# A change to a kernel

A Trainium2 kernel in raw Bass. Each change is traced through the code before it is run; then its result is given, and at the end why.

## The inputs

From the reference program:

~~~python
kernel_name = 'mk_dlrm_tower_d1_rec_r8_7601f8'
~~~

The reference program's inputs, by name, type and shape:

~~~text
dense_ctx: float32 [1024, 16]
ids: int32 [1024, 39]
tbl_0: float32 [12500, 16]
tbl_1: float32 [12500, 16]
tbl_2: float32 [125000, 16]
tbl_3: float32 [125000, 16]
tbl_4: float32 [125000, 16]
tbl_5: float32 [1000, 16]
tbl_6: float32 [1250, 16]
tbl_7: float32 [12500, 16]
tbl_8: float32 [1000, 16]
tbl_9: float32 [125000, 16]
tbl_10: float32 [1250, 16]
tbl_11: float32 [12500, 16]
tbl_12: float32 [1250, 16]
tbl_13: float32 [12500, 16]
tbl_14: float32 [125000, 16]
tbl_15: float32 [12500, 16]
tbl_16: float32 [125000, 16]
tbl_17: float32 [1000, 16]
tbl_18: float32 [125000, 16]
tbl_19: float32 [1250, 16]
tbl_20: float32 [125000, 16]
tbl_21: float32 [1000, 16]
tbl_22: float32 [12500, 16]
tbl_23: float32 [125000, 16]
tbl_24: float32 [12500, 16]
tbl_25: float32 [1000, 16]
tbl_26: float32 [12500, 16]
tbl_27: float32 [1000, 16]
tbl_28: float32 [1250, 16]
tbl_29: float32 [12500, 16]
tbl_30: float32 [12500, 16]
tbl_31: float32 [1000, 16]
tbl_32: float32 [1250, 16]
tbl_33: float32 [1250, 16]
tbl_34: float32 [125000, 16]
tbl_35: float32 [1250, 16]
tbl_36: float32 [125000, 16]
tbl_37: float32 [1250, 16]
tbl_38: float32 [125000, 16]
W_top1: float32 [208, 512]
b_top1: float32 [512]
W_top2: float32 [512, 256]
b_top2: float32 [256]
W_top3: float32 [256, 1]
L0_rec_W0: float32 [1521, 128]
L0_rec_W1: float32 [2496, 128]
~~~

## The kernel

This version passes the check below. Lines that stand in the diff are not repeated here, as marked.

~~~python
from contextlib import ExitStack
import numpy as np
import concourse.bass as bass
from concourse import mybir
FIELDS, DIM, BATCH = 39, 16, 1024
HALF, WIDE = 64, 128
DENSE, TOP1, TOP2 = 16, 512, 256
P = 128
U = 512
S = U // DIM
UNITS = BATCH // S
RU = 4
ROUNDS = UNITS // RU
RS = RU * S
FB, FG = P // S, 10
EB = 6
CYC = 3
PAIR0 = FIELDS * CYC
NEAR, FAR = 4, 3
TILES0 = NEAR + FAR
HOP = 20
ROWS = FIELDS + HOP + CYC - 1
STORED = FB * FG
WRAPS = [(STORED, 0, 1, S, P), (STORED + FB - 1, 1, 5, 0, P), (STORED + 5 * FB - 1, 5, 6, 0, (ROWS - STORED - 5 * FB + 1) * S)]
GI, SI = 8, 5
GJ, TJ = 16, 4
DVE_LO = (2, 2, 2, 3)
POOL_LO = (2, 2, 1, 0)
SPLIT = tuple(a + b for a, b in zip(DVE_LO, POOL_LO))
PLAIN = tuple(SI - n for n in SPLIT)
REST = tuple(SI - n for n in DVE_LO)
DMAX, LMAX, SMAX, RMAX = max(DVE_LO), max(POOL_LO), max(SPLIT), max(REST)
NSPLIT, NPLAIN = sum(SPLIT), sum(PLAIN)
S_AT = [sum(SPLIT[:t]) for t in range(TJ)]
P_AT = [sum(PLAIN[:t]) for t in range(TJ)]
# ... lines 36 to 52 stand in the diff
    x_dram = nc.dram_tensor("x_dram", (UNITS, ROWS, U), f32, kind="Internal").ap()
    h_dram = nc.dram_tensor("h_dram", (UNITS, HALF, U), f32, kind="Internal").ap()
    X_UNIT, H_UNIT = ROWS * U, HALF * U
    with ExitStack() as ctx:
        def sb(name, shape, dtype=f32):
            return ctx.enter_context(nc.sbuf_tensor(name, shape, dtype))
        def ps(name, shape):
            return ctx.enter_context(nc.psum_tensor(name, shape, f32))
        def sem(name):
            return ctx.enter_context(nc.semaphore(name))
        w0_sb = sb("w0_sb", [PAIR0, TILES0, WIDE])
        w1_sb = sb("w1_sb", [P, NPLAIN, WIDE])
        w1_hi = sb("w1_hi", [P, NSPLIT, WIDE], f32r)
        w1_lo = sb("w1_lo", [P, NSPLIT, WIDE], f32r)
        wt1_sb = sb("wt1_sb", [P, 2, TOP1])
        wt2_sb = sb("wt2_sb", [P, M1, TOP2])
        wt3_sb = sb("wt3_sb", [P, M2])
        bt1_sb = sb("bt1_sb", [P, M1])
        bt2_sb = sb("bt2_sb", [P, M2])
        ids_sb = sb("ids_sb", [P, UNITS * FG], i32)
        base_sb = sb("base_sb", [P, FG], i32)
        emb = [sb(f"emb{q}", [P, FG, DIM]) for q in range(EB)]
        own = sb("own", [PAIR0, U])
        hop = sb("hop", [PAIR0, U])
        near = sb("near", [PAIR0, NEAR, U])
        feat_rep = [sb(f"feat_rep{k}", [P, SI, U]) for k in range(2)]
        hid_rep = [sb(f"hid_rep{k}", [P, TJ, U]) for k in range(2)]
        z0 = sb("z0", [PAIR0, TILES0, U])
        zr = [sb(f"zr{k}", [P, RMAX, U]) for k in range(ZR_BUFS)]
        z_hi = [sb(f"z_hi{k}", [P, SMAX, U], f32r) for k in range(HI_BUFS)]
        z_lo = [sb(f"z_lo{k}", [P, DMAX, U], f32r) for k in range(LO_BUFS)]
        z_plo = [sb(f"z_plo{k}", [P, LMAX, U], f32r) for k in range(PLO_BUFS)]
        act0 = [sb(f"act0_{k}", [P, U]) for k in range(2)]
        act1 = [sb(f"act1_{k}", [P, U]) for k in range(2)]
        low = sb("low", [P, BATCH])
        top0 = low[0:DIRECT_DENSE, :]
        y_sb = low[96:97, :]
# ... lines 90 to 105 stand in the diff
        w1_rounded = sem("w1_rounded")
        w1_parted = sem("w1_parted")
        gathered = [sem(f"gathered{q}") for q in range(EB)]
        x_stored = [sem(f"x_stored{q}") for q in range(EB)]
        near_in = sem("near_in")
        own_in = sem("own_in")
        hop_in = sem("hop_in")
        feat_in = [sem(f"feat_in{k}") for k in range(2)]
        hid_in = [sem(f"hid_in{k}") for k in range(2)]
        factor_moved = sem("factor_moved")
        z0_made = sem("z0_made")
        zs_made = sem("zs_made")
        zr_made = sem("zr_made")
        hi_made = sem("hi_made")
        phi_made = sem("phi_made")
        lo_made = sem("lo_made")
        plo_made = sem("plo_made")
        cur0_done = sem("cur0_done")
        zr_used = sem("zr_used")
        hi_used = sem("hi_used")
        lo_used = sem("lo_used")
        plo_used = sem("plo_used")
        act0_done = sem("act0_done")
        act1_done = sem("act1_done")
        h_stored = [sem(f"h_stored{k}") for k in range(2)]
        sum0_done = sem("sum0_done")
        sum1_done = sem("sum1_done")
        mlp_mm = sem("mlp_mm")
# ... lines 134 to 140 stand in the diff
            return sum(m % TJ in POOLED for m in range(n + 1))
        block = ctx.enter_context(nc.Block())
        @block.gpsimd
        def _(pool):
            def gather(k):
                u, g = divmod(k, FG)
                q = u % EB
                if u >= EB and g == 0:
                    pool.wait_ge(x_stored[q], stored(u - EB))
                nc.gpsimd.indirect_dma_start(
                    emb[q][:, g, :], None, table,
                    bass.IndirectOffsetOnAxis(ids_sb[:, k:k + 1], 0)).then_inc(gathered[q], 16)
            def make_plo(u, t):
                n, k = TJ * u + t, pooled(u, t)
                pool.wait_ge(phi_made, k + 1)
                if k >= PLO_BUFS:
                    pool.wait_ge(plo_used, k - PLO_BUFS + 1)
                nc.gpsimd.tensor_tensor(z_plo[k % PLO_BUFS][:, 0:POOL_LO[t], :], zr[n % ZR_BUFS][:, 0:POOL_LO[t], :],
                                        z_hi[n % HI_BUFS][:, DVE_LO[t]:SPLIT[t], :].bitcast(f32), ALU.subtract).then_inc(plo_made, 1)
            pool.wait_ge(rows_made, 1)
            for k in range(FIRST_UNITS * FG):
                gather(k)
            k = FIRST_UNITS * FG
            for u in range(UNITS):
                for t in range(TJ):
                    if t in POOLED:
                        make_plo(u, t)
                    for _ in range(POOL_GATHERS[t]):
                        if k < min(u + EB, UNITS) * FG:
                            gather(k)
                            k += 1
        @block.sync
        def _(sp):
            sp.dma_start(ids_sb[:], ids).then_inc(ids_in, 16)
# ... lines 175 to 180 stand in the diff
                q = u % EB
# ... lines 182 to 198 stand in the diff
                    [U, FIELDS], [U, CYC], [1, U]])).then_inc(hop_in, 16)
            def load_feat(u):
                if u == 1:
                    sp.wait_ge(w1_parted, 1)
                if u >= 2:
                    sp.wait_ge(zr_made, TJ * (u - 1))
                sp.dma_start(feat_rep[u % 2][:], bass.AP(x_dram.tensor, u * X_UNIT, [
                    [0, GJ], [SI * U, GI], [1, SI * U]])).then_inc(feat_in[u % 2], 16)
            def store_hidden(u):
                sp.wait_ge(act0_done, u + 1)
# ... lines 209 to 217 stand in the diff
                sp.dma_start(wt1_sb[0:HALF, 0, :], w_top1[0:HALF, :]).then_inc(mlp_in, 16)
                sp.dma_start(wt1_sb[:, 1, :], w_top1[HALF:HALF + P, :]).then_inc(mlp_in, 16)
                sp.dma_start(wt1_sb[HALF:DIRECT_DENSE, 0, :], w_top1[HALF + P:, :]).then_inc(mlp_in, 16)
                sp.dma_start(wt2_sb[:], w_top2.rearrange("(k p) m -> p k m", p=P)).then_inc(mlp_in, 16)
                sp.dma_start(wt3_sb[:], w_top3).then_inc(mlp_in, 16)
                sp.dma_start(bt1_sb[:], b_top1).then_inc(mlp_in, 16)
# ... lines 224 to 250 stand in the diff
            sp.wait_ge(y_stored, 16)
        @block.scalar
        def _(act):
            act.wait_ge(w1_in, 32)
# ... lines 255 to 269 stand in the diff
                if n >= HI_BUFS:
                    act.wait_ge(hi_used, n - HI_BUFS + 1)
                    act.wait_ge(plo_made, pooled_to(n - HI_BUFS))
                nc.scalar.activation(z_hi[n % HI_BUFS][:, 0:DVE_LO[t], :], zs[:, 0:DVE_LO[t], :], ACT.Copy).then_inc(hi_made, 1)
            def round_phi(u, t):
                n = TJ * u + t
                act.wait_ge(zr_made, n + 1)
                nc.scalar.activation(z_hi[n % HI_BUFS][:, DVE_LO[t]:SPLIT[t], :], zr[n % ZR_BUFS][:, 0:POOL_LO[t], :], ACT.Copy).then_inc(phi_made, 1)
# ... lines 278 to 296 stand in the diff
            def move(*f):
                move_factor(FACTOR_AT[f])
            def mlp1(r):
                act.wait_ge(mlp_mm, 3 * r + 1)
                for m in range(M1):
                    nc.scalar.activation(h1[:, m, :], mlp_ps[:, m, :], ACT.Relu, bias=bt1_sb[:, m:m + 1]).then_inc(mlp_act, 1)
            def mlp2(r):
                act.wait_ge(mlp_mm, 3 * r + 2)
                for m in range(M2):
                    nc.scalar.activation(h2[:, m, :], mlp_ps[:, m, :], ACT.Relu, bias=bt2_sb[:, m:m + 1]).then_inc(mlp_act, 1)
            def mlp3(r):
                act.wait_ge(mlp_mm, 3 * r + 3)
                nc.scalar.activation(y_sb[:, r * RS:(r + 1) * RS], mlp_ps[0:1, M2, :], ACT.Copy).then_inc(mlp_act, 1)
            def store_hidden(u):
# ... lines 311 to 347 stand in the diff
                    mlp1(r)
                elif r >= 0 and q == 2:
# ... lines 350 to 355 stand in the diff
                if u + 3 < UNITS:
# ... lines 357 to 362 stand in the diff
            mlp3(ROUNDS - 1)
        @block.vector
        def _(dve):
            dve.wait_ge(ids_in, 32)
            nc.vector.tensor_tensor(ids_sb[:].rearrange("p (u g) -> p u g", g=FG), ids_sb[:].rearrange("p (u g) -> p u g", g=FG),
                                    base_sb[:].unsqueeze(1).broadcast_to([P, UNITS, FG]), ALU.add).then_inc(rows_made, 1)
            dve.wait_ge(w0_in, 32)
# ... lines 370 to 402 stand in the diff
                if n >= LO_BUFS:
                    dve.wait_ge(lo_used, n - LO_BUFS + 1)
                nc.vector.tensor_tensor(z_lo[n % LO_BUFS][:, 0:DVE_LO[t], :], zs[:, 0:DVE_LO[t], :],
                                        z_hi[n % HI_BUFS][:, 0:DVE_LO[t], :].bitcast(f32), ALU.subtract).then_inc(lo_made, 1)
            def sum0(u):
                dve.wait_ge(act0_done, u + 1)
                nc.vector.tensor_reduce(top0[0:HALF, u * S:(u + 1) * S], act0[u % 2][0:HALF, :].rearrange("p (s d) -> p s d", d=DIM), AX.X, ALU.add).then_inc(sum0_done, 1)
# ... lines 410 to 422 stand in the diff
                make_products(u, 0)
                make_lo(u, 0)
                if ahead:
# ... lines 426 to 452 stand in the diff
            def pool_lo(u, t):
# ... lines 454 to 487 stand in the diff
                pe.wait_ge(sum1_done, RU * r + RU)
                if r:
                    pe.wait_ge(mlp_act, GROUPS * r)
                for m in range(M1):
                    for part, src in enumerate((top0, top1)):
                        last = nc.tensor.matmul(mlp_ps[:, m, :], wt1_sb[0:src.shape[0], part, m * P:(m + 1) * P],
                                                src[:, r * RS:(r + 1) * RS], start=part == 0, stop=part == 1)
                last.then_inc(mlp_mm, 1)
            def mlp2(r):
                pe.wait_ge(mlp_act, GROUPS * r + M1)
                for m in range(M2):
                    for k in range(M1):
                        last = nc.tensor.matmul(mlp_ps[:, m, :], wt2_sb[:, k, m * P:(m + 1) * P], h1[:, k, :],
                                                start=k == 0, stop=k == M1 - 1)
                last.then_inc(mlp_mm, 1)
            def mlp3(r):
                pe.wait_ge(mlp_act, GROUPS * r + M1 + M2)
                for k in range(M2):
                    last = nc.tensor.matmul(mlp_ps[0:1, M2, :], wt3_sb[:, k:k + 1], h2[:, k, :],
# ... lines 507 to 517 stand in the diff
                if r >= 0 and q == 1:
                    mlp1(r)
                elif r >= 0 and q == 2:
# ... lines 521 to 527 stand in the diff
            mlp2(ROUNDS - 1)
            mlp3(ROUNDS - 1)
def pair_rows():
    ij = np.full((FIELDS, CYC, TILES0), -1)
    ji = ij.copy()
    def pair(i, c, t, a, b, far):
        if far <= FIELDS // 2:
            ij[i, c, t] = a * FIELDS + b
            if far:
                ji[i, c, t] = b * FIELDS + a
    for i in range(FIELDS):
        for c in range(CYC):
            for t in range(NEAR):
                pair(i, c, t, i, (i + NEAR * c + t) % FIELDS, NEAR * c + t)
# ... lines 542 to 547 stand in the diff
    a = {k: np.asarray(v) for k, v in inputs.items()}
    tables = [a[f"tbl_{f}"] for f in range(FIELDS)]
    begin = np.cumsum([0] + [t.shape[0] for t in tables])[:FIELDS].astype(np.int32)
    fields = np.append(np.arange(FIELDS), 0)
    ids = a["ids"][:, fields].reshape(UNITS, S, FG, FB).transpose(3, 1, 0, 2).reshape(P, UNITS * FG)
    id_base = np.repeat(begin[fields].reshape(FG, FB).T, S, axis=0)
# ... lines 554 to 559 stand in the diff
    w1_split = np.concatenate([w1[:, t, :SPLIT[t]] for t in range(TJ)], 1)
# ... lines 561 to 567 stand in the diff
    }
    arrays = {k: np.ascontiguousarray(v) for k, v in arrays.items()}
    nc = bacc.Bacc("TRN2", target_bir_lowering=False, num_devices=1)
    aps = {k: nc.dram_tensor(k, v.shape, mybir.dt.from_np(v.dtype), kind="ExternalInput").ap() for k, v in arrays.items()}
    out = nc.dram_tensor("out", (BATCH, 1), mybir.dt.float32, kind="ExternalOutput").ap()
    tower(nc, out=out, **aps)
    r = run_bass_kernel_spmd(nc, [arrays], core_ids=[0])
    return r.results[0]["out"]
~~~

## The check

Each version is built for the chip and then run in the instruction-level simulator with its race detector on. The run must end, and the outputs must be finite and agree with the reference within bounds. A version can fail by a data race, a semaphore race, a deadlock, NaN or inf, wrong values, a read of memory that it has not written, or a refusal by the build. The simulator fills memory that was never written with NaN and refuses most reads of bytes that still belong to an earlier tile. The race detector takes semaphore waits and drains, with what follows from them, as order. Queue order serves between TensorE's matmuls and transposes, except in the row-tile case below; on another engine it does not order a compute instruction's write after an earlier compute instruction's read, whatever the distance. It also counts as data races, when nothing orders them, two engines on one PSUM bank and 32-partition quadrant, reads included; two matmuls from different row tiles of one tiling mode into one bank and quadrant; and two Pool instructions in which different Q7 cores both read or both write the same 16 partitions, the cores being counted from each operand's start partition. A wait on an engine's compute instruction covers its earlier compute instructions. Most reads of SBUF or PSUM bytes last written under another tensor's name are refused, padding included.

## Change 1, to the kernel above

~~~diff
--- before.py
+++ after.py
@@ -36,17 +36,24 @@
 POOLED = [t for t in range(TJ) if POOL_LO[t]]
 NPOOLED = len(POOLED)
 ZR_BUFS, HI_BUFS, LO_BUFS, PLO_BUFS = 3, 3, 2, 2
-FIRST_UNITS, POOL_GATHERS = 4, (2, 3, 3, 4)
+FIRST_UNITS, POOL_GATHERS = 3, (2, 3, 3, 4)
+LATE_NEAR = {1: 1, 2: 0, 3: 0}
 DIRECT_DENSE = HALF + DENSE
 M1, M2 = TOP1 // P, TOP2 // P
 GROUPS = M1 + M2 + 1
-FACTORS = [("own", 0, 0), ("hop", 0, 0), ("own", 1, 0), ("hop", 1, 0)]
-for _u in range(UNITS):
-    _own, _hop = ([("own", _u + 2, 0)], [("hop", _u + 2, 0)]) if _u + 2 < UNITS else ([], [])
+FACTORS = [("own", 0, 0), ("hop", 0, 0), ("hid", 0, 0), ("own", 1, 0), ("hid", 0, 1), ("hop", 1, 0),
+           ("hid", 0, 2), ("hid", 0, 3), ("own", 2, 0), ("hop", 2, 0)]
+for _u in range(1, UNITS):
     _hid = [("hid", _u, t) for t in range(TJ)]
-    FACTORS += _hid[:2] + _own + _hop + _hid[2:] if _u == 0 else _own + _hid[:1] + _hop + _hid[1:]
+    if _u + 2 < UNITS:
+        _n = LATE_NEAR.get(_u, -1) + 1
+        FACTORS += _hid[:_n] + [("own", _u + 2, 0)] + _hid[_n:_n + 1] + [("hop", _u + 2, 0)] + _hid[_n + 1:]
+    else:
+        FACTORS += _hid
 FACTOR_AT = {f: k for k, f in enumerate(FACTORS)}
-def tower(nc, table, ids, id_base, w0_ij, w0_ji, w1_split, w1_plain, dense_t, w_top1, b_top1, w_top2, b_top2,
+MOVED = [f for f in FACTORS if f[:2] not in (("own", 0), ("hop", 0), ("hid", 0))]
+MOVED_AT = {f: k for k, f in enumerate(MOVED)}
+def tower(nc, table, ids, id_base, w0_ij, w0_ji, sel_pair, sel_hid, w1_split, w1_plain, dense_t, w_top1, b_top1, w_top2, b_top2,
           w_top3, out):
     f32, f32r, i32 = mybir.dt.float32, mybir.dt.float32r, mybir.dt.int32
     ALU, ACT, AX = mybir.AluOpType, mybir.ActivationFunctionType, mybir.AxisListType
@@ -90,16 +97,24 @@
         top1 = sb("top1", [P, BATCH])
         h1 = sb("h1", [P, M1, RS])
         h2 = sb("h2", [P, M2, RS])
+        pair_pick = hid_rep[0][0:FIELDS, :, :].rearrange("p t u -> p (t u)")[:, 0:(NEAR + 2) * PAIR0].rearrange("p (n l) -> p n l", l=PAIR0)
+        hid_pick = hid_rep[0][HALF:P, 2, :].rearrange("p (t l) -> p t l", l=P)
+        x_first = hid_rep[0][0:FIELDS, 3, :]
         w0_back = z0[:, :, 0:WIDE]
         w1_whole = feat_rep[1][:].rearrange("p s u -> p (s u)")[:, 0:NSPLIT * WIDE].rearrange("p (n l) -> p n l", l=WIDE)
         cur0 = ps("cur0", [P, U])
-        cur1 = ps("cur1", [P, U])
         factor = [ps(f"factor{k}", [P, U]) for k in range(2)]
-        zs = ps("zs", [P, DMAX, U])
+        wide = ps("wide", [P, DMAX + 1, U])
+        zs = wide[:, 0:DMAX, :]
+        cur1 = wide[:, DMAX, :]
         mlp_ps = ps("mlp_ps", [P, M1, RS])
         ids_in = sem("ids_in")
         rows_made = sem("rows_made")
         w0_in = sem("w0_in")
+        picks_in = sem("picks_in")
+        x_first_in = sem("x_first_in")
+        pair_spread = sem("pair_spread")
+        hid_spread = sem("hid_spread")
         w1_in = sem("w1_in")
         mlp_in = sem("mlp_in")
         w0_folded = sem("w0_folded")
@@ -134,7 +149,13 @@
         mlp_act = sem("mlp_act")
         y_stored = sem("y_stored")
         def stored(u):
-            return 16 * (1 + len(WRAPS)) * (u // EB + 1)
+            return 16 * (1 + len(WRAPS)) * (u // EB + 1) - (16 * len(WRAPS) if u % EB == 0 else 0)
+        def h_at(u):
+            return 16 * ((u + 1) // 2)
+        def near_made(u):
+            return 2 * u + 2
+        def far_made(u):
+            return 2 * u + 3
         def pooled(u, t):
             return NPOOLED * u + POOLED.index(t)
         def pooled_to(n):
@@ -175,6 +196,8 @@
             sp.dma_start(base_sb[:], id_base).then_inc(ids_in, 16)
             sp.dma_start(w0_sb[:], w0_ij).then_inc(w0_in, 16)
             sp.dma_start(w0_back, w0_ji).then_inc(w0_in, 16)
+            sp.dma_start(pair_pick, sel_pair).then_inc(picks_in, 16)
+            sp.dma_start(hid_pick, sel_hid).then_inc(picks_in, 16)
             sp.dma_start(w1_whole, w1_split).then_inc(w1_in, 16)
             sp.dma_start(w1_sb[:], w1_plain).then_inc(w1_in, 16)
             def store_x(u):
@@ -182,17 +205,20 @@
                 sp.wait_ge(gathered[q], 16 * FG * (u // EB + 1))
                 sp.dma_start(bass.AP(x_dram.tensor, u * X_UNIT, [[DIM, P], [FB * U, FG], [1, DIM]]),
                              emb[q][:, :, :]).then_inc(x_stored[q], 16)
-                for row, g0, g1, p0, p1 in WRAPS:
+                for row, g0, g1, p0, p1 in WRAPS if u else []:
                     sp.dma_start(bass.AP(x_dram.tensor, u * X_UNIT + row * U, [[DIM, p1 - p0], [FB * U, g1 - g0], [1, DIM]]),
                                  emb[q][p0:p1, g0:g1, :]).then_inc(x_stored[q], 16)
+            def load_first():
+                sp.wait_ge(x_stored[0], stored(0))
+                sp.dma_start(x_first, bass.AP(x_dram.tensor, 0, [[U, FIELDS], [1, U]])).then_inc(x_first_in, 16)
             def load_pair(u):
                 sp.wait_ge(x_stored[u % EB], stored(u))
-                if u:
-                    sp.wait_ge(factor_moved, FACTOR_AT["hop", u - 1, 0] + 1)
+                if u > 1:
+                    sp.wait_ge(factor_moved, MOVED_AT["hop", u - 1, 0] + 1)
                 sp.dma_start(own[:], bass.AP(x_dram.tensor, u * X_UNIT, [
                     [U, FIELDS], [0, CYC], [1, U]])).then_inc(own_in, 16)
-                if u:
-                    sp.wait_ge(z0_made, 2 * u)
+                if u > 1:
+                    sp.wait_ge(z0_made, far_made(u - 1))
                 sp.dma_start(near[:], bass.AP(x_dram.tensor, u * X_UNIT, [
                     [U, FIELDS], [NEAR * U, CYC], [1, NEAR * U]])).then_inc(near_in, 16)
                 sp.dma_start(hop[:], bass.AP(x_dram.tensor, u * X_UNIT + HOP * U, [
@@ -209,9 +235,12 @@
                 sp.dma_start(bass.AP(h_dram.tensor, u * H_UNIT, [[U, HALF], [1, U]]),
                              act0[u % 2][HALF:, :]).then_inc(h_stored[u % 2], 16)
             def load_hidden(u):
-                if u >= 2:
-                    sp.wait_ge(factor_moved, FACTOR_AT["hid", u - 2, TJ - 1] + 1)
-                sp.wait_ge(h_stored[u % 2], 16 * (u // 2 + 1))
+                if u == 2:
+                    sp.wait_ge(pair_spread, NEAR + 2)
+                    sp.wait_ge(hid_spread, TJ)
+                elif u > 2:
+                    sp.wait_ge(factor_moved, MOVED_AT["hid", u - 2, TJ - 1] + 1)
+                sp.wait_ge(h_stored[u % 2], h_at(u))
                 sp.dma_start(hid_rep[u % 2][:], bass.AP(h_dram.tensor, u * H_UNIT, [
                     [TJ * U, GJ], [0, GI], [1, TJ * U]])).then_inc(hid_in[u % 2], 16)
             def load_tower():
@@ -224,27 +253,27 @@
                 sp.dma_start(bt2_sb[:], b_top2).then_inc(mlp_in, 16)
                 sp.dma_start(top0[HALF:DIRECT_DENSE, :], dense_t).then_inc(mlp_in, 16)
             store_x(0)
-            load_pair(0)
+            load_first()
+            load_feat(0)
             store_x(1)
-            sp.wait_ge(near_in, 16)
-            sp.wait_ge(hop_in, 16)
-            load_feat(0)
             load_pair(1)
             store_x(2)
+            load_feat(1)
             load_pair(2)
             load_hidden(1)
-            load_feat(1)
             for u in range(UNITS):
-                if u + 3 < UNITS:
+                if u > max(LATE_NEAR) and u + 3 < UNITS:
                     store_x(u + 3)
                 if 0 < u < UNITS - 1:
                     load_feat(u + 1)
                     load_hidden(u + 1)
+                if u <= max(LATE_NEAR):
+                    store_x(u + 3)
                 if u + 3 < UNITS:
                     load_pair(u + 3)
                 if u + 2 < UNITS:
                     store_hidden(u + 2)
-                if u == 1:
+                if u == 3:
                     load_tower()
             sp.wait_ge(mlp_act, GROUPS * ROUNDS)
             sp.dma_start(out.rearrange("b o -> o b"), y_sb[:]).then_inc(y_stored, 16)
@@ -255,15 +284,18 @@
             nc.scalar.activation(w1_hi[:], w1_whole, ACT.Copy).then_inc(w1_rounded, 1)
             def relu0(u):
                 act.wait_ge(cur0_done, u + 1)
+                if u == 2:
+                    act.wait_ge(hid_spread, TJ)
+                elif u > 2:
+                    act.wait_ge(h_stored[u % 2], h_at(u - 2))
                 if u >= 2:
-                    act.wait_ge(h_stored[u % 2], 16 * (u // 2))
                     act.wait_ge(sum0_done, u - 1)
                 nc.scalar.activation(act0[u % 2][:], cur0[:], ACT.Relu).then_inc(act0_done, 1)
             def relu1(u):
                 act.wait_ge(lo_used, TJ * (u + 1))
                 if u >= 2:
                     act.wait_ge(sum1_done, u - 1)
-                nc.scalar.activation(act1[u % 2][:], cur1[:], ACT.Relu).then_inc(act1_done, 1)
+                nc.scalar.activation(act1[u % 2][:], cur1, ACT.Relu).then_inc(act1_done, 1)
             def round_hi(u, t):
                 n = TJ * u + t
                 act.wait_ge(zs_made, n + 1)
@@ -278,19 +310,18 @@
             def move_factor(k):
                 kind, u, t = FACTORS[k]
                 if kind == "own":
-                    act.wait_ge(own_in, 16 * (u + 1))
+                    act.wait_ge(own_in, 16 * u)
                 elif kind == "hop":
-                    act.wait_ge(hop_in, 16 * (u + 1))
+                    act.wait_ge(hop_in, 16 * u)
                 elif t == 0:
-                    act.wait_ge(hid_in[u % 2], 16 * (u // 2 + 1))
-                if k >= 2:
-                    before, v, w = FACTORS[k - 2]
-                    if before == "own":
-                        act.wait_ge(z0_made, 2 * v + 1)
-                    elif before == "hop":
-                        act.wait_ge(z0_made, 2 * v + 2)
-                    else:
-                        act.wait_ge(zr_made, TJ * v + w + 1)
+                    act.wait_ge(hid_in[u % 2], h_at(u))
+                before, v, w = FACTORS[k - 2]
+                if before == "own":
+                    act.wait_ge(z0_made, near_made(v))
+                elif before == "hop":
+                    act.wait_ge(z0_made, far_made(v))
+                else:
+                    act.wait_ge(zr_made, TJ * v + w + 1)
                 src = {"own": own[:], "hop": hop[:], "hid": hid_rep[u % 2][:, t, :]}[kind]
                 rows = P if kind == "hid" else PAIR0
                 nc.scalar.activation(factor[k % 2][0:rows, :], src, ACT.Copy).then_inc(factor_moved, 1)
@@ -311,37 +342,7 @@
                 act.wait_ge(act0_done, u + 1)
                 act.dma_start(bass.AP(h_dram.tensor, u * H_UNIT, [[U, HALF], [1, U]]),
                               act0[u % 2][HALF:, :]).then_inc(h_stored[u % 2], 16)
-            move("own", 0, 0)
-            move("hop", 0, 0)
-            relu0(0)
-            store_hidden(0)
-            move("own", 1, 0)
-            move("hop", 1, 0)
-            act.wait_ge(h_stored[0], 16)
-            act.dma_start(hid_rep[0][:], bass.AP(h_dram.tensor, 0, [
-                [TJ * U, GJ], [0, GI], [1, TJ * U]])).then_inc(hid_in[0], 16)
-            relu0(1)
-            store_hidden(1)
-            move("hid", 0, 0)
-            for u in range(UNITS):
-                round_hi(u, 0)
-                if u:
-                    relu1(u - 1)
-                if 0 < u < UNITS - 2:
-                    move("hop", u + 2, 0)
-                round_phi(u, 0)
-                move("hid", u, 1)
-                round_hi(u, 1)
-                if u:
-                    move("hid", u, 2)
-                round_phi(u, 1)
-                if u == 0:
-                    move("own", 2, 0)
-                    move("hop", 2, 0)
-                    move("hid", 0, 2)
-                move("hid", u, 3)
-                if u + 2 < UNITS:
-                    relu0(u + 2)
+            def tower_step(u):
                 r, q = u // RU - 1, u % RU
                 if r >= 0 and q == 1:
                     act.wait_ge(mlp_in, 16 * 8)
@@ -350,6 +351,70 @@
                     mlp2(r)
                 elif r >= 0 and q == 3:
                     mlp3(r)
+            def unit_first():
+                relu0(0)
+                move("own", 1, 0)
+                round_hi(0, 0)
+                round_phi(0, 0)
+                move("hop", 1, 0)
+                round_hi(0, 1)
+                round_phi(0, 1)
+                round_hi(0, 2)
+                relu0(1)
+                store_hidden(1)
+                round_phi(0, 2)
+                move("own", 2, 0)
+                round_hi(0, 3)
+                move("hop", 2, 0)
+                relu0(2)
+                move("hid", 1, 0)
+            def unit_late(u):
+                if LATE_NEAR[u] == 1:
+                    move("hid", u, 1)
+                    round_hi(u, 0)
+                    relu1(u - 1)
+                    round_phi(u, 0)
+                    move("own", u + 2, 0)
+                    round_hi(u, 1)
+                    move("hid", u, 2)
+                    round_phi(u, 1)
+                    move("hop", u + 2, 0)
+                    round_hi(u, 2)
+                    move("hid", u, 3)
+                    round_phi(u, 2)
+                    round_hi(u, 3)
+                else:
+                    round_hi(u, 0)
+                    relu1(u - 1)
+                    move("own", u + 2, 0)
+                    round_phi(u, 0)
+                    move("hid", u, 1)
+                    move("hop", u + 2, 0)
+                    round_hi(u, 1)
+                    move("hid", u, 2)
+                    round_phi(u, 1)
+                    move("hid", u, 3)
+                    round_hi(u, 2)
+                    round_phi(u, 2)
+                    round_hi(u, 3)
+                relu0(u + 2)
+                if u + 1 not in LATE_NEAR:
+                    move("own", u + 3, 0)
+                move("hid", u + 1, 0)
+            def unit(u):
+                round_hi(u, 0)
+                relu1(u - 1)
+                if u < UNITS - 2:
+                    move("hop", u + 2, 0)
+                round_phi(u, 0)
+                move("hid", u, 1)
+                round_hi(u, 1)
+                move("hid", u, 2)
+                round_phi(u, 1)
+                move("hid", u, 3)
+                if u < UNITS - 2:
+                    relu0(u + 2)
+                tower_step(u)
                 round_hi(u, 2)
                 round_phi(u, 2)
                 round_hi(u, 3)
@@ -357,6 +422,12 @@
                     move("own", u + 3, 0)
                 if u + 1 < UNITS:
                     move("hid", u + 1, 0)
+            unit_first()
+            for u in range(1, UNITS):
+                if u in LATE_NEAR:
+                    unit_late(u)
+                else:
+                    unit(u)
             relu1(UNITS - 1)
             mlp1(ROUNDS - 1)
             mlp2(ROUNDS - 1)
@@ -370,33 +441,40 @@
             nc.vector.tensor_tensor(w0_sb[:], w0_sb[:], w0_back, ALU.add).then_inc(w0_folded, 1)
             dve.wait_ge(w1_rounded, 1)
             nc.vector.tensor_tensor(w1_lo[:], w1_whole, w1_hi[:].bitcast(f32), ALU.subtract).then_inc(w1_parted, 1)
+            def times_factor(out, left, k, rows, n):
+                nc_in = factor[k % 2][0:rows, :].unsqueeze(1).broadcast_to([rows, n, U])
+                return nc.vector.tensor_tensor(out, left, nc_in, ALU.mult)
+            def make_z0_first():
+                dve.wait_ge(w0_folded, 1)
+                dve.wait_ge(pair_spread, 3)
+                times_factor(z0[:, 0:2, :], wide[0:PAIR0, 0:2, :], 0, PAIR0, 2).then_inc(z0_made, 1)
+                dve.wait_ge(pair_spread, 5)
+                times_factor(z0[:, 2:NEAR, :], wide[0:PAIR0, 2:NEAR, :], 0, PAIR0, NEAR - 2).then_inc(z0_made, 1)
+                dve.wait_ge(pair_spread, 6)
+                times_factor(z0[:, NEAR:, :], wide[0:PAIR0, 0:FAR, :], 1, PAIR0, FAR).then_inc(z0_made, 1)
             def make_z0_near(u):
-                k = FACTOR_AT["own", u, 0]
-                dve.wait_ge(near_in, 16 * (u + 1))
-                dve.wait_ge(factor_moved, k + 1)
-                if u:
-                    dve.wait_ge(cur0_done, u)
-                else:
-                    dve.wait_ge(w0_folded, 1)
-                nc.vector.tensor_tensor(z0[:, 0:NEAR, :], near[:],
-                                        factor[k % 2][0:PAIR0, :].unsqueeze(1).broadcast_to([PAIR0, NEAR, U]), ALU.mult).then_inc(z0_made, 1)
+                dve.wait_ge(near_in, 16 * u)
+                dve.wait_ge(factor_moved, MOVED_AT["own", u, 0] + 1)
+                dve.wait_ge(cur0_done, u)
+                times_factor(z0[:, 0:NEAR, :], near[:], FACTOR_AT["own", u, 0], PAIR0, NEAR).then_inc(z0_made, 1)
             def make_z0_far(u):
-                k = FACTOR_AT["hop", u, 0]
-                dve.wait_ge(factor_moved, k + 1)
-                nc.vector.tensor_tensor(z0[:, NEAR:, :], near[:, 0:FAR, :],
-                                        factor[k % 2][0:PAIR0, :].unsqueeze(1).broadcast_to([PAIR0, FAR, U]), ALU.mult).then_inc(z0_made, 1)
+                dve.wait_ge(factor_moved, MOVED_AT["hop", u, 0] + 1)
+                times_factor(z0[:, NEAR:, :], near[:, 0:FAR, :], FACTOR_AT["hop", u, 0], PAIR0, FAR).then_inc(z0_made, 1)
             def make_products(u, t):
                 n, k = TJ * u + t, FACTOR_AT["hid", u, t]
-                dve.wait_ge(factor_moved, k + 1)
+                if u:
+                    dve.wait_ge(factor_moved, MOVED_AT["hid", u, t] + 1)
+                else:
+                    dve.wait_ge(hid_spread, t + 1)
                 if n:
                     dve.wait_ge(lo_made, n)
-                nc.vector.tensor_tensor(zs[:, 0:DVE_LO[t], :], feat_rep[u % 2][:, 0:DVE_LO[t], :],
-                                        factor[k % 2][:].unsqueeze(1).broadcast_to([P, DVE_LO[t], U]), ALU.mult).then_inc(zs_made, 1)
+                else:
+                    dve.wait_ge(z0_made, far_made(0))
+                times_factor(zs[:, 0:DVE_LO[t], :], feat_rep[u % 2][:, 0:DVE_LO[t], :], k, P, DVE_LO[t]).then_inc(zs_made, 1)
                 if n >= ZR_BUFS:
                     dve.wait_ge(zr_used, n - ZR_BUFS + 1)
                     dve.wait_ge(plo_made, pooled_to(n - ZR_BUFS))
-                nc.vector.tensor_tensor(zr[n % ZR_BUFS][:, 0:REST[t], :], feat_rep[u % 2][:, DVE_LO[t]:, :],
-                                        factor[k % 2][:].unsqueeze(1).broadcast_to([P, REST[t], U]), ALU.mult).then_inc(zr_made, 1)
+                times_factor(zr[n % ZR_BUFS][:, 0:REST[t], :], feat_rep[u % 2][:, DVE_LO[t]:, :], k, P, REST[t]).then_inc(zr_made, 1)
             def make_lo(u, t):
                 n = TJ * u + t
                 dve.wait_ge(hi_made, n + 1)
@@ -410,13 +488,39 @@
             def sum1(u):
                 dve.wait_ge(act1_done, u + 1)
                 nc.vector.tensor_reduce(top1[:, u * S:(u + 1) * S], act1[u % 2][:].rearrange("p (s d) -> p s d", d=DIM), AX.X, ALU.add).then_inc(sum1_done, 1)
-            for u in range(2):
-                make_z0_near(u)
-                make_z0_far(u)
-            sum0(0)
-            sum0(1)
-            for u in range(UNITS):
-                ahead = 0 < u < UNITS - 2
+            def unit_first():
+                make_z0_first()
+                sum0(0)
+                dve.wait_ge(feat_in[0], 16)
+                make_products(0, 0)
+                make_lo(0, 0)
+                make_z0_near(1)
+                make_products(0, 1)
+                make_lo(0, 1)
+                make_z0_far(1)
+                make_products(0, 2)
+                make_lo(0, 2)
+                make_products(0, 3)
+                make_z0_near(2)
+                make_lo(0, 3)
+                make_z0_far(2)
+                sum0(1)
+            def unit_late(u):
+                dve.wait_ge(feat_in[u % 2], 16 * (u // 2 + 1))
+                for t in range(TJ):
+                    make_products(u, t)
+                    make_lo(u, t)
+                    if t == LATE_NEAR[u]:
+                        make_z0_near(u + 2)
+                    elif t == LATE_NEAR[u] + 1:
+                        make_z0_far(u + 2)
+                        sum1(u - 1)
+                    elif t == 0:
+                        sum0(u + 1)
+                if LATE_NEAR[u] == 0:
+                    sum0(u + 2)
+            def unit(u):
+                ahead = u < UNITS - 2
                 if ahead:
                     make_z0_near(u + 2)
                 dve.wait_ge(feat_in[u % 2], 16 * (u // 2 + 1))
@@ -426,27 +530,46 @@
                     make_z0_far(u + 2)
                 make_products(u, 1)
                 make_lo(u, 1)
-                if u == 0:
-                    make_z0_near(2)
-                    make_z0_far(2)
-                else:
-                    sum1(u - 1)
+                sum1(u - 1)
                 make_products(u, 2)
                 make_lo(u, 2)
                 make_products(u, 3)
-                if u + 2 < UNITS:
+                if ahead:
                     sum0(u + 2)
                 make_lo(u, 3)
+            unit_first()
+            for u in range(1, UNITS):
+                if u in LATE_NEAR:
+                    unit_late(u)
+                else:
+                    unit(u)
             sum1(UNITS - 1)
         @block.tensor
         def _(pe):
+            def spread_pair():
+                pe.wait_ge(picks_in, 32)
+                pe.wait_ge(x_first_in, 16)
+                nc.tensor.matmul(factor[0][0:PAIR0, :], pair_pick[:, NEAR, :], x_first, start=True, stop=True).then_inc(pair_spread, 1)
+                for t in range(NEAR):
+                    nc.tensor.matmul(wide[0:PAIR0, t, :], pair_pick[:, t, :], x_first, start=True, stop=True).then_inc(pair_spread, 1)
+                nc.tensor.matmul(factor[1][0:PAIR0, :], pair_pick[:, NEAR + 1, :], x_first, start=True, stop=True).then_inc(pair_spread, 1)
+            def spread_hid(t):
+                if t == 0:
+                    pe.wait_ge(act0_done, 1)
+                elif t == TJ - 1:
+                    pe.wait_ge(z0_made, far_made(1))
+                else:
+                    pe.wait_ge(zr_made, t)
+                nc.tensor.matmul(factor[FACTOR_AT["hid", 0, t] % 2][:], hid_pick[:, t, :], act0[0][HALF:, :], start=True, stop=True).then_inc(hid_spread, 1)
             def layer0(u):
                 if u:
                     pe.wait_ge(act0_done, u)
-                pe.wait_ge(z0_made, 2 * u + 1)
+                    pe.wait_ge(z0_made, near_made(u))
                 for t in range(NEAR):
+                    if u == 0 and t % 2 == 0:
+                        pe.wait_ge(z0_made, t // 2 + 1)
                     nc.tensor.matmul(cur0[:], w0_sb[:, t, :], z0[:, t, :], start=t == 0, stop=False)
-                pe.wait_ge(z0_made, 2 * u + 2)
+                pe.wait_ge(z0_made, far_made(u))
                 for t in range(NEAR, TILES0):
                     last = nc.tensor.matmul(cur0[:], w0_sb[:, t, :], z0[:, t, :], start=False, stop=t == TILES0 - 1)
                 last.then_inc(cur0_done, 1)
@@ -454,34 +577,41 @@
                 n, k = TJ * u + t, pooled(u, t)
                 pe.wait_ge(plo_made, k + 1)
                 for s in range(POOL_LO[t]):
-                    last = nc.tensor.matmul(cur1[:], w1_hi[:, S_AT[t] + DVE_LO[t] + s, :], z_plo[k % PLO_BUFS][:, s, :], start=False, stop=False)
+                    last = nc.tensor.matmul(cur1, w1_hi[:, S_AT[t] + DVE_LO[t] + s, :], z_plo[k % PLO_BUFS][:, s, :], start=False, stop=False)
                 last.then_inc(plo_used, 1)
             def layer1(u):
                 for t in range(TJ):
                     n = TJ * u + t
+                    if u == 0 and t < 2:
+                        spread_hid(t + 1)
                     pe.wait_ge(zr_made, n + 1)
                     if t == 0 and u:
                         pe.wait_ge(act1_done, u)
                     for s in range(PLAIN[t]):
-                        last = nc.tensor.matmul(cur1[:], w1_sb[:, P_AT[t] + s, :], zr[n % ZR_BUFS][:, POOL_LO[t] + s, :],
+                        last = nc.tensor.matmul(cur1, w1_sb[:, P_AT[t] + s, :], zr[n % ZR_BUFS][:, POOL_LO[t] + s, :],
                                                 start=t == 0 and s == 0, stop=False)
                     last.then_inc(zr_used, 1)
                     pe.wait_ge(hi_made, n + 1)
                     for s in range(SPLIT[t]):
                         if s == DVE_LO[t]:
                             pe.wait_ge(phi_made, pooled(u, t) + 1)
-                        nc.tensor.matmul(cur1[:], w1_hi[:, S_AT[t] + s, :], z_hi[n % HI_BUFS][:, s, :], start=False, stop=False)
-                        last = nc.tensor.matmul(cur1[:], w1_lo[:, S_AT[t] + s, :], z_hi[n % HI_BUFS][:, s, :], start=False, stop=False)
+                        nc.tensor.matmul(cur1, w1_hi[:, S_AT[t] + s, :], z_hi[n % HI_BUFS][:, s, :], start=False, stop=False)
+                        last = nc.tensor.matmul(cur1, w1_lo[:, S_AT[t] + s, :], z_hi[n % HI_BUFS][:, s, :], start=False, stop=False)
                     last.then_inc(hi_used, 1)
                     if t - 1 in POOLED:
                         pool_lo(u, t - 1)
                     pe.wait_ge(lo_made, n + 1)
                     for s in range(DVE_LO[t]):
-                        last = nc.tensor.matmul(cur1[:], w1_hi[:, S_AT[t] + s, :], z_lo[n % LO_BUFS][:, s, :], start=False,
+                        last = nc.tensor.matmul(cur1, w1_hi[:, S_AT[t] + s, :], z_lo[n % LO_BUFS][:, s, :], start=False,
                                                 stop=t == TJ - 1 and s == DVE_LO[t] - 1)
                     last.then_inc(lo_used, 1)
                     if u == 0 and t == 1:
+                        layer0(1)
+                        spread_hid(3)
+                    elif u == 0 and t == 3:
                         layer0(2)
+                    elif u in LATE_NEAR and t == LATE_NEAR[u] + 1:
+                        layer0(u + 2)
             def mlp1(r):
                 pe.wait_ge(mlp_in, 16 * 8)
                 pe.wait_ge(sum0_done, RU * r + RU)
@@ -507,11 +637,12 @@
                                             start=k == 0, stop=k == M2 - 1)
                 last.then_inc(mlp_mm, 1)
             pe.wait_ge(w0_folded, 1)
-            pe.wait_ge(x_stored[0], stored(0))
-            for _ in range(8):
+            pe.wait_ge(gathered[0], 16 * FG)
+            for _ in range(6):
                 nc.tensor.matmul(mlp_ps[:].rearrange("p m n -> p (m n)"), w0_sb[:, 0, :], w0_sb[:, 0:U // WIDE, :], start=True, stop=True)
+            spread_pair()
             layer0(0)
-            layer0(1)
+            spread_hid(0)
             pe.wait_ge(w1_parted, 1)
             for u in range(UNITS):
                 r, q = u // RU - 1, u % RU
@@ -521,7 +652,7 @@
                     mlp2(r)
                 elif r >= 0 and q == 3:
                     mlp3(r)
-                if 0 < u < UNITS - 2:
+                if max(LATE_NEAR) < u < UNITS - 2:
                     layer0(u + 2)
                 layer1(u)
             mlp1(ROUNDS - 1)
@@ -542,6 +673,19 @@
             for t in range(FAR):
                 pair(i, c, NEAR + t, (i + HOP + c) % FIELDS, (i + NEAR * c + t) % FIELDS, HOP + c - NEAR * c - t)
     return ij.reshape(PAIR0, TILES0), ji.reshape(PAIR0, TILES0)
+def picks():
+    row = np.arange(PAIR0)
+    i, c = row // CYC, row % CYC
+    pair = np.zeros((FIELDS, NEAR + 2, PAIR0), np.float32)
+    for t in range(NEAR):
+        pair[(i + NEAR * c + t) % FIELDS, t, row] = 1
+    pair[i, NEAR, row] = 1
+    pair[(i + HOP + c) % FIELDS, NEAR + 1, row] = 1
+    p = np.arange(P)
+    hid = np.zeros((HALF, TJ, P), np.float32)
+    for t in range(TJ):
+        hid[p // GI * TJ + t, t, p] = 1
+    return pair, hid
 def kernel(**inputs):
     import concourse.bacc as bacc
     from concourse.bass_utils import run_bass_kernel_spmd
@@ -554,6 +698,7 @@
     w0 = a["L0_rec_W0"]
     w0 = np.concatenate([np.concatenate([w0[:, HALF:], w0[:, :HALF]], 1), np.zeros((1, WIDE), w0.dtype)])
     ij, ji = pair_rows()
+    sel_pair, sel_hid = picks()
     w1 = a["L0_rec_W1"].reshape(FIELDS, HALF, WIDE)
     w1 = np.concatenate([w1, np.zeros((GI * SI - FIELDS, HALF, WIDE), w1.dtype)])
     w1 = w1.reshape(GI, SI, GJ, TJ, WIDE).transpose(2, 0, 3, 1, 4).reshape(P, TJ, SI, WIDE)
@@ -561,7 +706,7 @@
     w1_plain = np.concatenate([w1[:, t, SPLIT[t]:] for t in range(TJ)], 1)
     arrays = {
         "table": np.concatenate(tables), "ids": ids, "id_base": id_base,
-        "w0_ij": w0[ij], "w0_ji": w0[ji], "w1_split": w1_split, "w1_plain": w1_plain, "dense_t": a["dense_ctx"].T,
+        "w0_ij": w0[ij], "w0_ji": w0[ji], "sel_pair": sel_pair, "sel_hid": sel_hid, "w1_split": w1_split, "w1_plain": w1_plain, "dense_t": a["dense_ctx"].T,
         "w_top1": a["W_top1"], "w_top2": a["W_top2"],
         "b_top1": a["b_top1"].reshape(-1, P).T, "b_top2": a["b_top2"].reshape(-1, P).T,
         "w_top3": a["W_top3"].reshape(-1, P).T,
~~~

### Trace

1. The diff, hunk by hunk.
 - Constants: `FIRST_UNITS` 3, `LATE_NEAR`, a new `FACTORS` order, `MOVED_AT`.
 - Views of `hid_rep[0]`: `pair_pick`, `hid_pick`, `x_first`. PSUM: `zs` and `cur1` become banks 0-2 and 3 of `wide`. Four new semaphores.
 - `stored`, `h_at`, `near_made`, `far_made`.
 - SP: picks loads, no WRAPS for unit 0, `load_first`, new waits and a new issue order.
 - ACT: `relu0` waits, `move_factor`, `unit_first`, `unit_late`, `unit`.
 - DVE: `make_z0_first`, `make_products` waits, the three unit bodies with their `sum0`/`sum1` calls.
 - PE: `spread_pair`, `spread_hid`, moved `layer0`, warm-up of 6.
 - Host: `picks()` and two inputs.

2. Space. PSUM holds `cur0` 1 bank, `factor` 2, `wide` 4 (DMAX = 3) and `mlp_ps` 4*128 fp32 = 1, so 8 banks. Fits. SBUF adds no tensor.

3. Do the views in `hid_rep[0]` overlap? `pair_pick` takes 6*117 = 702 columns on partitions 0-38 (planes 0 and 1). `hid_pick` is plane 2 on partitions 64-127, 4*128 = 512 columns. `x_first` is plane 3 on partitions 0-38. They are disjoint. `load_hidden(2)` overwrites them after `pair_spread` 6 and `hid_spread` 4, the full counts of both readers.

4. Is unit 0 complete without WRAPS? FB*FG = 40 rows are stored. `load_first` reads rows 0-38 and `load_feat(0)` rows 0-39. `stored(0)` = 64-48 = 16, and `stored(6)` = 128-48 = 80 = 16+64. The counts agree.

5. Factor banks. Indices: own0 0, hop0 1, hid00 2, own1 3, hid01 4, hop1 5, hid02 6, hid03 7, own2 8, hop2 9. `spread_hid(1)` reuses bank 0 after `zr_made` 1, `spread_hid(2)` after `zr_made` 2, and `spread_hid(3)` reuses bank 1 after `far_made(1)` = 5. ACT's own1 waits z0_made 3, hop1 waits 4, own2 waits zr_made 3, hop2 waits zr_made 4. Each wait covers the preceding reader of its bank.

6. Do row tiles collide? `spread_pair` has K = 39 from partition 0 and `spread_hid` has K = 64 from partition 64, both into `factor`. `spread_hid(0)` waits `act0_done` 1, which follows cur0_done 1, z0_made 3 and pair_spread 6. A semaphore chain orders them.

7. `MOVED` against ACT's order. Unit 0 moves own1, hop1, own2, hop2, hid10. Unit 1 moves hid11, own3, hid12, hop3, hid13, hid20. Unit 2 moves own4, hid21, hop4, hid22, hid23, hid30. Unit 3 ends with own6, hid40, and unit 4 begins with hop6. All match the list.

8. `make_z0_first` calls `times_factor(z0[:, 0:2, :], wide[0:PAIR0, 0:2, :], 0, ...)`. Both tensor inputs are PSUM: `wide` and `factor[0]`. The Trainium skill's PSUM page states that a VectorE instruction may take at most one tensor input from PSUM, and that trn2 reads the second as zeros without an error. On the chip z0 of unit 0 would be wrong. Whether the builder refuses it or the simulator models it cannot be read from the printed lines. This stays an open hazard beside whatever else is found.

9. `wide` in time. DVE reads banks 0-1 after pair_spread 3, banks 2-3 after 5, and banks 0-2 after 6. The first `zs` write waits `far_made(0)` = 3. The first `cur1` matmul waits zr_made 1, later than that. Nothing is left unordered.

10. `h_stored` and `hid_in`. `h_at(1)` = 16, `h_at(2)` = 16, `h_at(3)` = 32, matching one store per unit from unit 1. `relu0(2)` overwrites `act0[0]` after hid_spread 4 and sum0_done 1. `relu0(3)` waits h_stored[1] 16 and sum0_done 2. Covered.

11. Progress in unit 0. DVE's near(1) needs own1 and cur0_done 1. PE does `layer0(1)` after t = 1, then `spread_hid(3)`; DVE needs hid_spread 4 only for products(0,3). ACT's own2 needs `load_pair(2)`, whose waits are `x_stored[2]`, MOVED hop1 and z0_made 5, all reached earlier. `layer0(2)` comes after t = 3. Gathers for unit 3 finish during Pool unit 0 (30+12 = 42, 40 needed). No cycle appears.

12. Is every `sum0(u)` still issued? The old loop issued 0, 1 and then u+2 for each unit. The new calls are as follows.
 - `unit_first`: `sum0(0)`, `sum0(1)`.
 - `unit_late(1)`, `LATE_NEAR` = 1: t = 0 fails both comparisons and takes `elif t == 0: sum0(u + 1)`, hence sum0(2). t = 1 is near(3); t = 2 is far(3) and sum1(0). `if LATE_NEAR[u] == 0` is false.
 - `unit_late(2)`, `LATE_NEAR` = 0: t = 0 is near(4), t = 1 is far(4) and sum1(1), and t = 2, 3 do nothing. The tail issues sum0(4).
 - `unit_late(3)`: the tail issues sum0(5).
 - `unit(4)`: sum0(6), and onward to sum0(31) in `unit(29)`.
 `sum0(3)` is issued nowhere.

13. Does its absence stop anything early? The increments come from units 0, 1, 2, 4, 5. `relu0(4)` waits 3 and gets it. `relu0(5)` waits 4, met by sum0(4). `relu0(6)` waits 5, met by sum0(5). ACT proceeds.

14. First use. S = 32, so sum0(3) should write `top0[0:64, 96:128]`. At u = 5 PE runs `mlp1(0)`, with `pe.wait_ge(sum0_done, 4)`. The fourth increment is sum0(4), so the wait passes. The matmul reads `src[:, 0:128]` with src = `top0`, rows 0-79. `dense_t` fills rows 64-79 only, and `y_sb` is row 96. Columns 96-127 of rows 0-63 have no writer, so they hold the simulator's NaN fill.

15. Later consequence. Only 31 increments of `sum0_done` exist, while `mlp1(7)` waits 4*7+4 = 32. PE would stop there for ever, but this lies far behind the read at unit 5.

16. Are the sum1 calls complete? Units 1-3 issue sum1(0..2), `unit(u)` issues sum1(u-1), and the tail issues sum1(31). All 32 are present.

17. Ranking. The missing `sum0(3)` is certain on every schedule: it first shows as a read of never-written `low` bytes in `mlp1(0)`, and would end in a hang at `mlp1(7)`. The two-PSUM multiply comes earlier in time, but its effect in this check rests on unseen builder or simulator behaviour. The forecast is a failure on the unwritten read, with the NaN from it, a build refusal or the late hang as the alternatives.

Verdict before the run: it reads memory that it has not written, or goes out of bounds (chance of passing: 4 in 100).

### Result

The version was refused by the build.

~~~text
AssertionError: tensor_tensor: in0 and in1 cannot both be in PSUM; an instruction reads at most one non-scalar input from PSUM (copy one to SBUF first)
  line 540, in _: unit_first()
  line 492, in unit_first: make_z0_first()
  line 450, in make_z0_first: times_factor(z0[:, 0:2, :], wide[0:PAIR0, 0:2, :], 0, PAIR0, 2).then_inc(z0_made, 1)
  line 446, in times_factor: return nc.vector.tensor_tensor(out, left, nc_in, ALU.mult)
~~~

## Trying a fix

Step 8 found it: line 450 gives `wide` as in0 and, through line 446, `factor[0]` as in1, both PSUM. All three multiplies need an SBUF factor; idle `act1` serves, copied by ACT. Step 12's missing `sum0(3)` is mended too, by an unconditional tail call.

~~~diff
--- before.py
+++ after.py
@@ -115,4 +115,5 @@
         x_first_in = sem("x_first_in")
         pair_spread = sem("pair_spread")
+        spread_moved = sem("spread_moved")
         hid_spread = sem("hid_spread")
         w1_in = sem("w1_in")
@@ -352,5 +353,10 @@
                 elif r >= 0 and q == 3:
                     mlp3(r)
+            def move_spread(k, n):
+                act.wait_ge(pair_spread, n)
+                nc.scalar.activation(act1[k][0:PAIR0, :], factor[k][0:PAIR0, :], ACT.Copy).then_inc(spread_moved, 1)
             def unit_first():
+                move_spread(0, 1)
+                move_spread(1, NEAR + 2)
                 relu0(0)
                 move("own", 1, 0)
@@ -442,15 +448,16 @@
             dve.wait_ge(w1_rounded, 1)
             nc.vector.tensor_tensor(w1_lo[:], w1_whole, w1_hi[:].bitcast(f32), ALU.subtract).then_inc(w1_parted, 1)
-            def times_factor(out, left, k, rows, n):
-                nc_in = factor[k % 2][0:rows, :].unsqueeze(1).broadcast_to([rows, n, U])
+            def times_factor(out, left, k, rows, n, src=factor):
+                nc_in = src[k % 2][0:rows, :].unsqueeze(1).broadcast_to([rows, n, U])
                 return nc.vector.tensor_tensor(out, left, nc_in, ALU.mult)
             def make_z0_first():
                 dve.wait_ge(w0_folded, 1)
+                dve.wait_ge(spread_moved, 1)
                 dve.wait_ge(pair_spread, 3)
-                times_factor(z0[:, 0:2, :], wide[0:PAIR0, 0:2, :], 0, PAIR0, 2).then_inc(z0_made, 1)
+                times_factor(z0[:, 0:2, :], wide[0:PAIR0, 0:2, :], 0, PAIR0, 2, act1).then_inc(z0_made, 1)
                 dve.wait_ge(pair_spread, 5)
-                times_factor(z0[:, 2:NEAR, :], wide[0:PAIR0, 2:NEAR, :], 0, PAIR0, NEAR - 2).then_inc(z0_made, 1)
-                dve.wait_ge(pair_spread, 6)
-                times_factor(z0[:, NEAR:, :], wide[0:PAIR0, 0:FAR, :], 1, PAIR0, FAR).then_inc(z0_made, 1)
+                times_factor(z0[:, 2:NEAR, :], wide[0:PAIR0, 2:NEAR, :], 0, PAIR0, NEAR - 2, act1).then_inc(z0_made, 1)
+                dve.wait_ge(spread_moved, 2)
+                times_factor(z0[:, NEAR:, :], wide[0:PAIR0, 0:FAR, :], 1, PAIR0, FAR, act1).then_inc(z0_made, 1)
             def make_z0_near(u):
                 dve.wait_ge(near_in, 16 * u)
@@ -518,6 +525,5 @@
                     elif t == 0:
                         sum0(u + 1)
-                if LATE_NEAR[u] == 0:
-                    sum0(u + 2)
+                sum0(u + 2)
             def unit(u):
                 ahead = u < UNITS - 2
~~~

Each multiply now reads one PSUM tensor. `spread_moved` orders the copies before their readers, and `z0_made` 3 leads to the next writers of `factor`. `relu1(0)` and `relu1(1)` overwrite `act1` only behind `lo_used`, which follows `z0_made` 3. `sum0(3)` waits for `relu0(3)`, which needs nothing later from DVE, so all 32 sums are issued. No tensor is added. The remaining risk is a second fault that the build refusal hid in the reordered units. Chance of passing: 80 in 100.

The patched version passed the check.

The run confirms that the version with both repairs builds and passes; it was not run on a chip. Neither repair was tested alone. The patch cures the fault: the own and hop factors of unit 0 now reach DVE from SBUF. It gives up only the direct start: each multiply also waits for an ACT copy. `sum0(3)` could also go inside `unit_late(2)`, ahead of `sum0(4)`.

## Why change 1 failed

A VectorE instruction takes at most one tensor input from PSUM; the build's message gives the rule, and the Trainium skill's PSUM page states the same limit. A broadcast factor is still a tensor input, not a pointer scalar. Before the change the multiplies were safe because their left input was `near` or `feat_rep`, both in SBUF.

On a chip. The build refuses this version, so no program exists and nothing reaches a chip.

The trace in hindsight. Step 8 found the exact instruction and the rule, then set them aside: "Whether the builder refuses it or the simulator models it cannot be read from the printed lines." The check lists "a refusal by the build", and a skill page forbids the operand pair. A refusal comes before any simulated event, so step 17 and the verdict should have ranked it ahead of an unwritten read at unit 5.

Steps 12 to 15 recount correctly: `elif t == 0` is unreachable when `LATE_NEAR[u]` is 0, so `sum0(3)` is never issued. Its consequences were not run, because the build stopped first. In the patched version the tail of `unit_late` calls `sum0(u + 2)` for every late unit, which issues `sum0(3)`, `sum0(4)` and `sum0(5)`.

To carry over. When a change moves a tensor input of a VectorE instruction from SBUF to PSUM, trace all its tensor inputs to their declarations, through helpers and broadcasts. If two are in PSUM, rank a build refusal ahead of any fault that appears only in the run.
